# A change to a kernel

A Trainium2 kernel in Tile for eight cores. Each change is traced through the code before it is run; then its result is given, and at the end why.

## The inputs

From the reference program:

~~~python
kernel_name = 'mk_adj_preln_d1_adj_r2_481446'
_drawn_inputs = setup_float32
def setup_float32(seed: int=0):
    np.random.seed(seed)
    _w = jnp.asarray
    def _rec_inputs():
        import jax
        import jax.numpy as jnp
        _gk = jax.random.key(0)
        x = 7.22e-05 + 1 * jax.random.normal(jax.random.fold_in(_gk, 1), (64, 128, 1024), jnp.float32)
        _a = jax.random.bernoulli(jax.random.fold_in(_gk, 2), 0.125, (128, 128))
        _a = jnp.logical_or(_a, jnp.swapaxes(_a, -1, -2))
        _a = jnp.logical_or(_a, jnp.eye(128, dtype=bool))
        _af = _a.astype(jnp.float32)
        _af = _af * jax.random.uniform(jax.random.fold_in(_gk, 3), (128, 128), jnp.float32, 0.05, 0.27663)
        adj = _af
        return (x, adj)
    x, adj = _rec_inputs()
    def _L0_gnn_setup():
        import jax, jax.numpy as jnp
        import numpy as np
        N, B, T = (1024, 16, 128)
        key = jax.random.key(0)
        k1, k2, k3, k4 = jax.random.split(key, 4)
        x = jax.random.normal(k1, (B, T, N), dtype=jnp.float32)
        weight = jax.random.normal(k2, (T, T), dtype=jnp.float32) * (1.0 / np.sqrt(T))
        bias = jax.random.normal(k3, (T,), dtype=jnp.float32) * 0.01
        u = jax.random.uniform(k4, (N * N, 2), dtype=jnp.float32, minval=1e-06, maxval=1.0 - 1e-06)
        gumbel = -jnp.log(-jnp.log(u))
        return {'x': x, 'weight': weight, 'bias': bias, 'gumbel': gumbel}
    _L0_gnn_all = _L0_gnn_setup()
    _L0_gnn_in = {k: v for k, v in _L0_gnn_all.items() if k in ('bias', 'gumbel')}
    del _L0_gnn_all
    return {'x': x, 'adj': adj, 'L0_gnn_bias': _L0_gnn_in['bias'], 'L0_gnn_gumbel': _L0_gnn_in['gumbel']}
def setup_float32(seed=0):
    import zlib
    import numpy as np
    out = dict(_drawn_inputs(seed))
    spreads = {}
    factors = {'L0_gnn_bias': 8.0, 'L0_gnn_gumbel': 3.781}
    for name, (base, spread) in spreads.items():
        noise = np.random.default_rng([zlib.crc32(name.encode()), seed]).standard_normal(out[name].shape)
        drawn = base * np.exp(spread * noise) if base else spread * noise
        out[name] = jnp.asarray(drawn.astype(out[name].dtype))
    for name, factor in factors.items():
        out[name] = (out[name] * factor).astype(out[name].dtype)
    return out
def setup_inputs():
    return {k: jnp.asarray(v).astype(jnp.bfloat16) for k, v in setup_float32(0).items()}
~~~

## The kernel

This version passes the check below.

~~~python
from concourse import mybir
import concourse.bass as bass
from concourse.libnrt import ArmIdentity, get_dma_mask_from_physical
BF = mybir.dt.bfloat16
F32 = mybir.dt.float32
F16 = mybir.dt.float16
OP = mybir.AluOpType
ACT = mybir.ActivationFunctionType
ET = mybir.EngineType
GROUPS = [list(range(8))]
B, T, N, NB, NA = 8, 128, 1024, 8, 4
PACK = 2048.0
ROUND = 1.5 * 2.0 ** 34
def input_shard_spec():
    return {"x": (("core_a", "core_b", "hbm"), None, None)}
def _rank_map():
    table = {}
    for k in range(128):
        arm = ArmIdentity(k, n=128)
        table[arm.logical] = arm.pa
    return table
def kernel(tc, ins, outs):
    nc = tc.nc
    out = outs[0]
    x, wt, bias, gum = ins["x"], ins["adj"], ins["L0_gnn_bias"], ins["L0_gnn_gumbel"]
    phys = _rank_map()
    def pieces(b):
        n = (4, 4, 2, 2, 2, 1, 1, 1)[b]
        return [(i * N // n, (i + 1) * N // n) for i in range(n)]
    def n_sem(bs):
        return sum(len(pieces(b)) for b in bs)
    def links(rs):
        return sum(
            bin(get_dma_mask_from_physical(phys[r].phys, phys[0].phys)).count("1") for r in rs
        )
    ov = out[:, :, :].rearrange("(r b) t n -> b t r n", b=B)
    near_r, far_r, all_r = (1, 4), (4, 8), (1, 8)
    def own(b, lo, hi):
        nc.sync.dma_start(out=out[b][:, lo:hi], in_=xt[b][:, lo:hi])
    def others(oc, sem, slot, b, lo, hi, rr):
        src = slot[:, rr[0] - 1:rr[1] - 1, lo:hi]
        oc.wait_inc(sem, links(range(*rr)), acquire=[src])
        nc.sync.dma_start(out=ov[b][:, rr[0]:rr[1], lo:hi], in_=src)
    def ship(oc, bs, slot, sems, entry):
        for arm in tc.SwitchCoreId([ET.Pool], n=128):
            me = arm.logical % 8
            if me == 0:
                oc.wait_entry_barrier(synchronizes=entry)
                continue
            to = phys[arm.logical - me]
            mask = get_dma_mask_from_physical(arm.pa.phys, to.phys)
            for b in bs:
                for lo, hi in pieces(b):
                    oc.remote_dma(
                        slot(b)[:, me - 1, lo:hi], xt[b][:, lo:hi],
                        remote_sem=sems[b, lo][0 if me < 4 else 1],
                        pid=to.pnc, routing_id=to.rid, dma_engine_mask=mask,
                    )
    keep = tc.sbuf_pool(name="keep", bufs=1)
    keep_p = keep.__enter__()
    psum = tc.psum_pool(name="psum", bufs=4)
    psum_p = psum.__enter__()
    def bank(shape=(128, 512), dt=F32):
        return psum_p.tile(list(shape), dt, name="ps", tag="ps")
    def xbank():
        return psum_p.tile([128, 512], F32, name="px", tag="px")
    xt = [keep_p.tile([128, N], BF, name=f"x{b}") for b in range(B)]
    xw = keep_p.tile([128, NB, B, 128], BF, name="xw")
    wg = [keep_p.tile([128, 8, 256], BF, name=f"wg{q}") for q in range(4)]
    dvg = keep_p.tile([128, 8], F32, name="dvg")
    dbg = keep_p.tile([128, N], BF, name="dbg")
    bias_s = keep_p.tile([128, 1], BF, name="bias_s")
    bias_f = keep_p.tile([128, 1], F32, name="bias_f")
    wk = keep_p.tile([128, N], BF, name="wk")
    ident = keep_p.tile([128, 128], BF, name="ident")
    ones_b = keep_p.tile([128, 128], BF, name="ones_b")
    recv_a = keep_p.tile([128, NA, 7, N], BF, name="recv_a")
    fin_pool = tc.sbuf_pool(name="fin", bufs=2)
    fin = fin_pool.__enter__()
    pro = tc.sbuf_pool(name="pro", bufs=1)
    pro_p = pro.__enter__()
    def sb(name, shape, dt=BF):
        return pro_p.tile(list(shape), dt, name=name)
    part = sb("part", [128, 2, 8, 64])
    e1 = sb("e1", [128, 2, 8, 64])
    xn_own = sb("xn_own", [128, 128])
    xn = sb("xn", [128, 2, 8, 64])
    dp = sb("dp", [128, 8], F32)
    dvb = keep_p.tile([128, 8], BF, name="dvb")
    dpg = sb("dpg", [128, 8, 8], F32)
    pack = ((0, 128), (512, 128), (256, 128), (768, 64), (896, 64))
    g_own = [sb(f"g_own{lo}", [128, n], F16) for lo, n in pack]
    g = [sb(f"g{lo}", [128, 8, n], F16) for lo, n in pack]
    w_s = sb("w_s", [128, 128])
    for b in range(B):
        nc.sync.dma_start(out=xt[b][:], in_=x[b])
    nc.sync.dma_start(out=w_s[:], in_=wt[:, :])
    eps_t = sb("eps_t", [128, 1], F32)
    tiny_t = sb("tiny_t", [128, 1], F32)
    warm = sb("warm", [128, 1], F32)
    nc.vector.memset(eps_t[:], 1e-5)
    nc.vector.memset(tiny_t[:], 1e-30)
    nc.scalar.activation(warm[:], eps_t[:], ACT.Abs_reciprocal_sqrt)
    nident = sb("nident", [128, 128])
    big = sb("big", [128, 128])
    unround_t = sb("unround_t", [128, 1], F32)
    nc.vector.memset(unround_t[:], -ROUND / PACK)
    nc.vector.memset(ones_b[:], 1.0)
    def eye(t, v):
        nc.gpsimd.memset(t, 0.0)
        nc.gpsimd.affine_select(
            out=t, in_=t, pattern=[[-1, 128]], compare_op=OP.not_equal,
            fill=v, base=0, channel_multiplier=1,
        )
    with tc.collective(
        replica_groups=GROUPS,
        shared_outs=[e1[:], xn[:], *[t[:] for t in g], *[w[:] for w in wg], dpg[:], recv_a[:]],
        sems=15 + 4 + n_sem(range(NA)),
    ) as cc:
      with tc.manual_schedule(engines={ET.PE, ET.Activation, ET.DVE, ET.Pool}):
        s = cc.sems
        pid = nc.partition_id()
        grow = sb("grow", [128, N, 2])
        gcol = sb("gcol", [128, NB, 128, 2])
        gv = gum[:, :].rearrange("(i j) c -> i (j c)", j=N)
        gt = gv.rearrange("(m p) f -> p m f", p=128)
        for i in range(2):
            nc.sync.dma_start(
                out=grow[i * 64:i * 64 + 64].rearrange("p j c -> p (j c)"),
                in_=gv[i * 512:i * 512 + 512][bass.ds(pid * 64, 64), :],
            )
        for i in range(2):
            nc.sync.dma_start(
                out=gcol[:, :, i * 64:i * 64 + 64, :].rearrange("p m j c -> p m (j c)"),
                in_=gt[:, :, i * 1024:i * 1024 + 1024][:, :, bass.ds(pid * 128, 128)],
            )
        nc.sync.dma_start(out=bias_s[:], in_=bias[:].rearrange("(p f) -> p f", f=1))
        eye(ident[:], 1.0)
        eye(nident[:], -1.0)
        eye(big[:], PACK)
        h = [sb(f"h{b}", [128, N]) for b in range(B)]
        wb = [sb(f"wb{b}", [128, 128]) for b in range(B)]
        diag = [sb(f"diag{b}", [128, 128]) for b in range(B)]
        spans = ((0, 192), (192, 512), (512, 704), (704, 1024))
        pavg = [bank((128, hi - lo)) for lo, hi in spans]
        negm = sb("negm", [128, B], F32)
        ssq = sb("ssq", [128, B], F32)
        rstd = sb("rstd", [128, B], F32)
        piv = sb("piv", [128, 2, 2], F32)
        stats = sb("stats", [128, 2, 6], F32)
        mv = sb("mv", [128, 2], F32)
        junk_v = sb("junk_v", [128, N])
        junk_a = sb("junk_a", [128, N])
        pend = []
        def owned(t, r):
            return t[:, r * 128:r * 128 + 128]
        def natural(t, lo, hi):
            v = t[:].rearrange("p (r h i) -> p h r i", r=8, h=2)
            return v if hi - lo == N else v[:, lo // 512, lo % 512 // 64:(hi - 1) % 512 // 64 + 1, :]
        def split(ap, n):
            if n == N:
                return ap.rearrange("p (h r i) -> p h r i", h=2, r=8)
            return ap.rearrange("p (r i) -> p r i", i=64)
        def xw_mm(b):
            for c in range(2):
                pxw = xbank()
                for mm in range(4):
                    m = c * 4 + mm
                    nc.tensor.matmul(
                        pxw[:, mm * 128:(mm + 1) * 128], owned(h[b], m), wb[b][:],
                        start=True, stop=True,
                    )
                pend.append((b, c, pxw))
        def xw_evac(n, eng=None):
            for _ in range(n):
                b, c, pxw = pend.pop(0)
                o, i = xw[:, c * 4:c * 4 + 4, b, :], pxw[:].rearrange("p (m o) -> p m o", m=4)
                if eng is nc.vector:
                    nc.vector.tensor_copy(o, i)
                else:
                    nc.scalar.copy(o, i)
        def col(t, b):
            return t[:, b:b + 1]
        def scaled(dst, src, b):
            nc.gpsimd.tensor_tensor(dst, src, col(rstd, b).to_broadcast([128, 128]), OP.mult)
        def total(b):
            nc.vector.tensor_scalar(
                junk_v[:], xt[b][:], -1.0 / N, 0.0, OP.mult, OP.add, accum_out=col(negm, b)
            )
        def square(b, shift):
            nc.scalar.activation(
                junk_a[:], xt[b][:], ACT.Square, bias=shift, accum_out=col(ssq, b)
            )
        def relu(b):
            nc.vector.tensor_scalar(
                natural(h[b], 0, N), split(xt[b][:], N), col(negm, b), 0.0, OP.add, OP.max
            )
        def root(s0, s1):
            nc.scalar.activation(
                rstd[:, s0:s1], ssq[:, s0:s1], ACT.Abs_reciprocal_sqrt, bias=eps_t[:], scale=1.0 / N
            )
        def avg_mm(b, c0=0, c1=4):
            for ps, (lo, hi) in list(zip(pavg, spans))[c0:c1]:
                nc.tensor.matmul(
                    ps[:], diag[b][:], natural(h[b], lo, hi), start=(b == 1), stop=(b == 7)
                )
        d_row = sb("d_row", [128, N], F32)
        def keep_warm(n, src, ps):
            for _ in range(n):
                nc.tensor.matmul(ps[:], ident[:], src, start=True, stop=True)
        keep_warm(12, xt[0][:, 0:512], xbank())
        for b in range(2):
            nc.vector.tensor_scalar(piv[:, 0, b:b + 1], xt[b][:, 0:1], -1.0, None, OP.mult)
            square(b, piv[:, 0, b:b + 1])
            total(b)
            if b == 0:
                nc.gpsimd.tensor_scalar(
                    natural(h[0], 0, N), split(xt[0][:], N), negm[:, 0:1], 0.0, OP.add, OP.max
                )
        nc.vector.tensor_tensor(piv[:, 1, :], piv[:, 0, :], negm[:, 0:2], OP.subtract)
        total(2)
        nc.vector.tensor_tensor(piv[:, 0, :], piv[:, 1, :], piv[:, 1, :], OP.mult)
        relu(1)
        nc.vector.scalar_tensor_tensor(
            ssq[:, 0:2], piv[:, 0, :], -float(N), ssq[:, 0:2], OP.mult, OP.add
        )
        nc.vector.tensor_scalar(ssq[:, 0:2], ssq[:, 0:2], 0.0, None, OP.max)
        total(3)
        square(2, col(negm, 2))
        root(0, 2)
        square(3, col(negm, 3))
        nc.vector.bn_stats(stats[:, 0, :], xt[4][:, 0:512])
        total(5)
        square(5, col(negm, 5))
        nc.vector.bn_stats(stats[:, 1, :], xt[4][:, 512:1024])
        total(6)
        root(2, 4)
        square(6, col(negm, 6))
        nc.vector.bn_aggr(mv[:], stats[:].rearrange("p k f -> p (k f)"))
        relu(2)
        nc.vector.tensor_scalar(col(ssq, 4), mv[:, 1:2], float(N), None, OP.mult)
        nc.vector.tensor_scalar(col(negm, 4), mv[:, 0:1], -1.0, None, OP.mult)
        total(7)
        root(4, 7)
        square(7, col(negm, 7))
        root(7, 8)
        relu(3)
        relu(4)
        relu(5)
        relu(6)
        relu(7)
        nc.vector.tensor_scalar(diag[7][:], ident[:], col(rstd, 7), None, OP.mult)
        for b in range(2):
            scaled(diag[b][:], ident[:], b)
        for b in range(2):
            scaled(wb[b][:], w_s[:], b)
        for b in range(2, 7):
            scaled(diag[b][:], ident[:], b)
        for b in range(2, 5):
            scaled(wb[b][:], w_s[:], b)
        for b in (1, 0):
            avg_mm(b)
        for b in range(2):
            xw_mm(b)
        for b in range(2, 6):
            avg_mm(b)
        for c in range(0, 4, 2):
            avg_mm(6, c, c + 2)
            avg_mm(7, c, c + 2)
        pf = part[:].rearrange("p h s f -> p (h s f)")
        for i, (lo, hi) in enumerate(spans):
            (nc.scalar.copy if i % 2 else nc.vector.tensor_copy)(pf[:, lo:hi], pavg[i][:])
            if i % 2:
                c = i // 2
                inc = cc.remote_dma_broadcast_einops(
                    e1[:, c], part[:, c], remote_sem=s[c], rearrange="R p S f -> S p R f"
                )
                cc.wait_inc(s[c], inc, acquire=[e1[:, c]])
        nc.vector.tensor_tensor(d_row[:], grow[:, :, 1], grow[:, :, 0], OP.subtract)
        thr_row = sb("thr_row", [128, N], F32)
        pts = []
        for c in range(2):
            pt = bank()
            for mm in range(4):
                m = c * 4 + mm
                o = pt[:, mm * 128:(mm + 1) * 128]
                nc.tensor.matmul(o, gcol[:, m, :, 1], ident[:], start=True, stop=False)
                nc.tensor.matmul(o, gcol[:, m, :, 0], nident[:], start=False, stop=True)
            pts.append(pt)
        xw_evac(2)
        def threshold(c):
            sl = slice(c * 512, c * 512 + 512)
            nc.vector.tensor_tensor(thr_row[:, sl], d_row[:, sl], pts[c][:], OP.min)
            ps = slice(c * 64, c * 64 + 64)
            own = thr_row[ps, sl][:, bass.ds(pid * 64, 64)]
            nc.vector.scalar_tensor_tensor(own, ident[ps, ps], -1e30, own, OP.mult, OP.add)
        threshold(0)
        sq = sb("sq", [128, 2, 64])
        nrm = sb("nrm", [128, 2, 64], F32)
        pas = [bank((128, 128)) for _ in range(2)]
        for c in range(2):
            for r in range(8):
                nc.tensor.matmul(
                    pas[c][:, 0:64], ident[:], e1[:, c, r, :], start=(r == 0), stop=(r == 7)
                )
            nc.scalar.activation(sq[:, c], pas[c][:, 0:64], ACT.Square)
        for c in range(2):
            pa, pss = pas[c][:, 0:64], pas[c][:, 64:128]
            nc.tensor.matmul(pss, ones_b[:], sq[:, c], start=True, stop=True)
            nc.scalar.activation(nrm[:, c], pss, ACT.Abs_reciprocal_sqrt, bias=tiny_t[:])
            mine = xn_own[:, c * 64:c * 64 + 64]
            nc.vector.scalar_tensor_tensor(mine, nrm[:, c], 1.0 / 64e-12, pa, OP.min, OP.mult)
            inc = cc.remote_dma_broadcast_einops(
                xn[:, c], mine, remote_sem=s[2 + c], repeat="R p f -> S p R f"
            )
            cc.wait_inc(s[2 + c], inc, acquire=[xn[:, c]])
        threshold(1)
        nc.gpsimd.tensor_copy(bias_f[:], bias_s[:])
        for b in range(5, 8):
            scaled(wb[b][:], w_s[:], b)
        xw_mm(2)
        xw_evac(4)
        pcs = [bank() for _ in range(2)]
        keep_warm(2, h[2][:, 0:512], pcs[0])
        nm_row = sb("nm_row", [128, N])
        adj = sb("adj", [128, N])
        nm_col = sb("nm_col", [128, NB, 128], F16)
        cnt = sb("cnt", [128, 6], F32)
        pks = [bank() for _ in range(2)]
        pns = [xbank() for _ in range(2)]
        def send_g(j):
            lo, n = pack[j]
            pq = pks[j % 2][:, j // 2 * 128:j // 2 * 128 + n]
            for c, w in enumerate((nident, big)):
                nc.tensor.matmul(
                    pq, w[:], natural(nm_row, lo + c * n, lo + c * n + n), start=(c == 0), stop=(c == 1)
                )
            nc.scalar.copy(g_own[j][:], pq)
            inc = cc.remote_dma_broadcast_einops(
                g[j][:], g_own[j][:], remote_sem=s[4 + j], repeat="R p f -> S p R f"
            )
            cc.wait_inc(s[4 + j], inc, acquire=[g[j][:]])
        def turn(c):
            for r in range(4):
                nc.tensor.matmul(
                    pns[c][:, r * 128:r * 128 + 128], owned(nm_row, c * 4 + r), ident[:],
                    start=True, stop=True,
                )
            o, i = nm_col[:, c * 4:c * 4 + 4, :], pns[c][:].rearrange("p (m f) -> p m f", m=4)
            nc.scalar.copy(o, i)
        def cos_mm(c):
            nc.tensor.matmul(
                pcs[c][:], xn_own[:], xn[:, c].rearrange("p r f -> p (r f)"), start=True, stop=True
            )
        cos_mm(0)
        cos_mm(1)
        for j, q in enumerate((0, 2, 1, 3)):
            o = q % 2 * 256
            sl = slice(q * 256, q * 256 + 256)
            nc.vector.scalar_tensor_tensor(
                natural(nm_row, q * 256, q * 256 + 256), split(pcs[q // 2][:, o:o + 256], 256), 1.0,
                split(thr_row[:, sl], 256), OP.mult, OP.is_gt, accum_out=cnt[:, q:q + 1],
            )
            send_g(j)
            if j == 1:
                turn(0)
        turn(1)
        send_g(4)
        xw_mm(3)
        xw_evac(1)
        nc.vector.tensor_reduce(cnt[:, 4:5], cnt[:, 0:4], mybir.AxisListType.X, OP.add)
        nc.vector.tensor_scalar(cnt[:, 5:6], cnt[:, 4:5], 1.0, -1e30, OP.is_le, OP.mult)
        for c in range(2):
            sl = slice(c * 512, c * 512 + 512)
            nc.vector.scalar_tensor_tensor(
                adj[:, sl], pcs[c][:], cnt[:, 5:6], d_row[:, sl], OP.add, OP.is_gt
            )
        sent = iter(s[10:15])
        def send_w(q, lo=0, hi=256):
            sem = next(sent)
            inc = cc.remote_dma_broadcast_einops(
                wg[q][:, :, lo:hi], wk[:, q * 256 + lo:q * 256 + hi], remote_sem=sem, repeat="R p f -> S p R f"
            )
            cc.wait_inc(sem, inc, acquire=[wg[q][:, :, lo:hi]])
        csq = sb("csq", [128, N])
        def weigh(lo, hi, eng=nc.vector):
            eng.tensor_tensor(wk[:, lo:hi], csq[:, lo:hi], adj[:, lo:hi], OP.mult)
        pcn = []
        shapes = ([128, 128], [128, 128], [128, 128], [128, 2, 64])
        second = [sb(f"second{j}", v, F32) for j, v in enumerate(shapes)]
        first_m = [sb(f"first{j}", v, F32) for j, v in enumerate(shapes)]
        def count(j):
            n = pack[j][1]
            pcn.append(bank((128, 128))[:, 0:n])
            for r in range(8):
                nc.tensor.matmul(
                    pcn[j], nm_col[:, r, :], g[j][:, r, :], start=(r == 0), stop=(r == 7)
                )
        def halve(j):
            lo, n = pack[j]
            nc.vector.tensor_scalar(second[j][:], pcn[j], PACK / 4, ROUND, OP.add, OP.add)
            nc.scalar.activation(
                csq[:, lo + n:lo + 2 * n], second[j][:], ACT.Square,
                bias=unround_t[:], scale=1.0 / PACK,
            )
        def other(j):
            lo, n = pack[j]
            nc.vector.scalar_tensor_tensor(
                first_m[j][:], second[j][:], ROUND, pcn[j], OP.subtract, OP.subtract
            )
            nc.scalar.activation(csq[:, lo:lo + n], first_m[j][:], ACT.Square)
        for j in range(3):
            count(j)
            halve(j)
            other(j)
            if j:
                lo = pack[j - 1][0]
                weigh(lo, lo + 256, nc.vector if j == 1 else nc.gpsimd)
                send_w(0) if j == 1 else send_w(2, 0, 160)
        tail = csq[:, 768:1024].rearrange("p (j c f) -> p c j f", j=2, c=2)
        for j in (3, 4):
            count(j)
            nc.vector.tensor_scalar(
                second[3][:, j - 3], pcn[j], PACK / 4, ROUND, OP.add, OP.add
            )
        nc.scalar.activation(
            tail[:, 1], second[3][:], ACT.Square, bias=unround_t[:], scale=1.0 / PACK
        )
        for j in (3, 4):
            nc.vector.scalar_tensor_tensor(
                first_m[3][:, j - 3], second[3][:, j - 3], ROUND, pcn[j], OP.subtract, OP.subtract
            )
        nc.scalar.activation(tail[:, 0], first_m[3][:], ACT.Square)
        weigh(256, 512)
        weigh(768, 1024)
        xw_mm(4)
        keep_warm(3, nm_row[:, 0:512], bank())
        pd0 = bank()
        pd = pd0[:, 0:8]
        for k in range(2 * NB):
            nc.tensor.matmul(
                pd[k // 8 * 64:k // 8 * 64 + 64, k % 8:k % 8 + 1], wk[:, k * 64:k * 64 + 64],
                ones_b[:, 0:1], start=True, stop=True,
            )
        nc.vector.tensor_copy(dp[:], pd)
        inc = cc.remote_dma_broadcast_einops(dpg[:], dp[:], remote_sem=s[9], repeat="R p f -> S p R f")
        cc.wait_inc(s[9], inc, acquire=[dpg[:]])
        send_w(2, 160, 256)
        send_w(1)
        send_w(3)
        xw_mm(5)
        xw_evac(4)
        xw_evac(1, nc.vector)
        xw_mm(6)
        xw_mm(7)
        keep_warm(1, nm_row[:, 0:512], pd0)
        dd = sb("dd", [128, 4, 8], F32)
        nc.vector.tensor_reduce(
            dd[:, 0, :], dpg[:].rearrange("p r k -> p k r"), mybir.AxisListType.X, OP.add
        )
        nc.scalar.activation(dd[:, 2, :], dd[:, 0, :], ACT.Abs_reciprocal_sqrt, bias=tiny_t[:])
        nc.vector.tensor_scalar(dd[:, 3, :], dd[:, 0, :], 1.0, None, OP.min)
        nc.vector.tensor_tensor(dvg[:], dd[:, 2, :], dd[:, 3, :], OP.mult)
        nc.vector.tensor_tensor(dvb[:], dd[:, 2, :], dd[:, 3, :], OP.mult)
        dv7 = sb("dv7", [128, 1], F32)
        nc.gpsimd.tensor_tensor(dv7[:], dd[:, 2, 7:8], dd[:, 3, 7:8], OP.mult)
        nc.gpsimd.tensor_tensor(
            xw[:, 7, 0], xw[:, 7, 0], dv7[:].to_broadcast([128, 128]), OP.mult
        )
        for m in range(5):
            nc.vector.tensor_scalar(xw[:, m, 0], xw[:, m, 0], dvg[:, m:m + 1], None, OP.mult)
        for m in range(5, NB - 1):
            nc.scalar.activation(xw[:, m, 0], xw[:, m, 0], ACT.Copy, scale=dvg[:, m:m + 1])
        def part_mm(po, b, lo, hi, ms=range(8)):
            for q in range(lo // 256, hi // 256):
                for m in ms:
                    nc.tensor.matmul(
                        po[:, q * 256 - lo:q * 256 - lo + 256],
                        xw[:, m, b, :], wg[q][:, m, :],
                        start=(m == ms[0]), stop=(m == ms[-1]),
                    )
        def finish(po, b, lo, hi):
            tmp = fin.tile([128, 512], F32, name="tmp")
            nc.vector.tensor_tensor(
                tmp[:, 0:hi - lo], po[:, 0:hi - lo],
                dbg[:, lo:hi], OP.mult,
            )
            xs = xt[b][:, lo:hi]
            nc.vector.scalar_tensor_tensor(xs, tmp[:, 0:hi - lo], bias_f[:], xs, OP.add, OP.add)
        def cuts(b):
            n = 256 if b < 2 else 512
            return [(lo, lo + n) for lo in range(0, N, n)]
        first = [(0, q * 256, q * 256 + 256) for q in range(4)]
        banks = {}
        dbb = [bank() for _ in range(2)]
        def spread(q):
            c, r0 = q // 2, q % 2 * 4
            for r in range(r0, r0 + 4):
                nc.tensor.matmul(
                    dbb[c][:, r * 64:r * 64 + 64], dvb[:, r:r + 1].to_broadcast([128, 128]),
                    ident[:, c * 64:c * 64 + 64], start=True, stop=True,
                )
        def settle(lo, hi):
            c = lo // 512
            nc.scalar.copy(dbg[:, lo:hi], dbb[c][:, lo - c * 512:hi - c * 512])
        spread(0)
        settle(0, 256)
        for i, p in enumerate(first):
            banks[p] = bank()
            part_mm(banks[p], *p, ms=(0, 5, 1, 7, 2, 6, 3, 4) if i == 0 else range(8))
            finish(banks[p], *p)
            if i == 0:
                for q in range(1, 4):
                    spread(q)
                settle(256, 512)
                settle(512, 1024)
        for b0, b1 in ((1, 2), (2, 4), (4, 8)):
            if b0 == 2:
                xw_evac(4)
            for m in range(NB):
                v = xw[:, m, b0:b1].rearrange("p b o -> p (b o)")
                nc.scalar.activation(v, v, ACT.Copy, scale=dvg[:, m:m + 1])
        for b in range(1, B):
            for i, (lo, hi) in enumerate(cuts(b)):
                po = bank() if b == 1 or i % 2 else xbank()
                part_mm(po, b, lo, hi)
                finish(po, b, lo, hi)
      it = iter(cc.sems[15:])
      sems = {
          (b, lo): [next(it), next(it)] if b == 0 else [next(it)] * 2
          for b in range(NA) for lo, _ in pieces(b)
      }
      ship(cc, range(NA), lambda b: recv_a[:, b], sems, [recv_a[:]])
      with tc.If(pid == 0):
          ps = pieces(0)
          own(0, *ps[0])
          for i, p in enumerate(ps):
              others(cc, sems[0, p[0]][0], recv_a[:, 0], 0, *p, near_r)
              others(cc, sems[0, p[0]][1], recv_a[:, 0], 0, *p, far_r)
              if i < 3:
                  own(0, *ps[i + 1])
          for b in range(1, NA):
              for lo, hi in pieces(b):
                  own(b, lo, hi)
                  others(cc, sems[b, lo][0], recv_a[:, b], b, lo, hi, all_r)
    pro.__exit__(None, None, None)
    rpool = tc.sbuf_pool(name="rpool", bufs=1)
    rp = rpool.__enter__()
    recv_b = rp.tile([128, B - NA, 7, N], BF, name="recv_b")
    rest = range(NA, B)
    with tc.collective(replica_groups=GROUPS, shared_outs=[recv_b[:]], sems=n_sem(rest), stream="out") as oc:
        it = iter(oc.sems)
        sems = {(b, lo): [next(it)] * 2 for b in rest for lo, _ in pieces(b)}
        ship(oc, rest, lambda b: recv_b[:, b - NA], sems, [recv_b[:]])
        with tc.If(pid == 0):
            for b in rest:
                for lo, hi in pieces(b):
                    own(b, lo, hi)
                    others(oc, sems[b, lo][0], recv_b[:, b - NA], b, lo, hi, all_r)
    rpool.__exit__(None, None, None)
    fin_pool.__exit__(None, None, None)
    psum.__exit__(None, None, None)
    keep.__exit__(None, None, None)
~~~

## The check

Each version is built for the chip and then run in the instruction-level simulator with its race detector on. The run must end, and the outputs must be finite and agree with the reference within bounds. A version can fail by a data race, a semaphore race, a deadlock, NaN or inf, wrong values, a read of memory that it has not written, or a refusal by the build. The simulator fills memory that was never written with NaN and refuses most reads of bytes that still belong to an earlier tile. Tile gives a tile its slot at its first write; tiles of one tag take their slots in the order in which the code first writes them, while other ready work may be reordered; a deadlock over slots is found when the kernel is built.

## Change 1, to the kernel above

~~~diff
--- before.py
+++ after.py
@@ -365,16 +365,23 @@
             if j == 1:
                 turn(0)
         turn(1)
+        xw_mm(3)
         send_g(4)
-        xw_mm(3)
         xw_evac(1)
-        nc.vector.tensor_reduce(cnt[:, 4:5], cnt[:, 0:4], mybir.AxisListType.X, OP.add)
-        nc.vector.tensor_scalar(cnt[:, 5:6], cnt[:, 4:5], 1.0, -1e30, OP.is_le, OP.mult)
         for c in range(2):
             sl = slice(c * 512, c * 512 + 512)
-            nc.vector.scalar_tensor_tensor(
-                adj[:, sl], pcs[c][:], cnt[:, 5:6], d_row[:, sl], OP.add, OP.is_gt
-            )
+            nc.vector.tensor_tensor(adj[:, sl], pcs[c][:], d_row[:, sl], OP.is_gt)
+            if c == 0:
+                nc.vector.tensor_reduce(cnt[:, 4:5], cnt[:, 0:4], mybir.AxisListType.X, OP.add)
+        nc.vector.tensor_scalar(cnt[:, 5:6], cnt[:, 4:5], 1.0, None, OP.is_le)
+        alone = sb("alone", [128, 128])
+        nc.gpsimd.tensor_tensor(
+            alone[:], ident[:], cnt[:, 5:6].to_broadcast([128, 128]), OP.mult
+        )
+        for c in range(2):
+            ps = slice(c * 64, c * 64 + 64)
+            me = adj[ps, c * 512:c * 512 + 512][:, bass.ds(pid * 64, 64)]
+            nc.gpsimd.tensor_tensor(me, alone[ps, ps], me, OP.is_lt)
         sent = iter(s[10:15])
         def send_w(q, lo=0, hi=256):
             sem = next(sent)
~~~

### Trace

1. The hunks, in diff order.
 - `xw_mm(3)` moves ahead of `send_g(4)`. It touches the `px` tag, `h[3]`, `wb[3]`, and PE queue order.
 - The two `adj` instructions lose the scalar `cnt[:, 5:6]` and become `nc.vector.tensor_tensor(... OP.is_gt)` on `pcs[c]` and `d_row`. The reduction into `cnt[:, 4:5]` moves between them.
 - `cnt[:, 5:6]` becomes a 0/1 flag, without the factor -1e30, and comes after both comparisons.
 - A new tile `alone` (bf16, [128, 128]) is written on Pool from `ident` and the flag.
 - Two new Pool instructions rewrite, in place, a 64 x 64 block of `adj` at column `c * 512 + pid * 64`.

2. Does the moved `xw_mm(3)` take a `px` slot that is still in use? The tag has four slots. First writes run as follows: the warm tile 1, `xw_mm(0)` tiles 2 and 3, `xw_mm(1)` tiles 4 and 5, `xw_mm(2)` tiles 6 and 7, `turn(0)` tile 8, `turn(1)` tile 9, `xw_mm(3)` tiles 10 and 11. `xw_evac(2)` drains 2 and 3; `xw_evac(4)` drains 4 to 7, all before `turn` in ACT order. Tiles 8 and 9 take slots freed by 4 and 5; tiles 10 and 11 take those of 6 and 7. All the releases sit earlier on ACT than `send_g(4)`, so PE never waits on a later ACT instruction. `turn(1)` still comes before `xw_mm(3)`, so the order of first writes within the tag is unchanged. There is no slot cycle.

3. Are the inputs of `xw_mm(3)` ready? `relu(3)` writes `h[3]` early on DVE. `for b in range(2, 5): scaled(wb[b][:], w_s[:], b)` writes `wb[3]` on Pool before the first average. Both have writers far earlier. `pend` receives (3,0) and (3,1), and the following `xw_evac(1)` pops (3,0), as before. The next evacuations, `xw_evac(4)` and `xw_evac(1, nc.vector)`, pop in the same sequence because no other append moved.

4. `send_g(4)` writes `pks[0][:, 256:320]`, whose slot was taken at `j = 0`. Its group opens with `start=True` and closes with `stop=True`, with no other group open in that bank between the two, since `xw_mm(3)` writes `px` banks. The Trainium skill's page on PSUM says `first_mm` clears bits and not data, so earlier finished columns survive. Only the time of the send shifts; semaphore `s[8]` keeps its single broadcast and wait.

5. `nc.vector.tensor_tensor(adj[:, sl], pcs[c][:], d_row[:, sl], OP.is_gt)`: is this legal with PSUM? The Trainium skill's page on PSUM allows one tensor input from PSUM on VectorE; here `pcs[c]` is the only one and `d_row` is in SBUF. The output is bf16 in SBUF, so the 4-byte PSUM write rule is not met. `d_row` is fully written by the earlier subtraction.

6. Does `pcs` live longer in a way that blocks `count`? The `ps` order is `pavg` 1-4, `pts` 5-6, `pas` 7-8, `pcs` 9-10, `pks` 11-12, then `pcn[0]` as 13. Tile 13 needs a released slot, and `pcs[0]` is last read by the `adj` comparison for `c = 0`. That comparison precedes every `halve` on DVE and needs nothing from `count`. The release no longer even waits for `cnt`. This closes.

7. Who writes `cnt` before its reads? `cnt[:, 0:4]` comes from the four `accum_out` columns q = 0, 2, 1, 3, all earlier on DVE. Column 4 is written after the first comparison and column 5 after the second, from column 4. `tensor_scalar(..., 1.0, None, OP.is_le)` has the same one-operation form as `piv`'s `-1.0, None, OP.mult`. The flag is 1.0 or 0.0 in F32. The single Pool reader comes afterwards, across engines, on a plain tile access that Tile orders.

8. Is the new mask the same function as the old one? Formerly a row with count at most 1 got -1e30 everywhere, so `adj` became 0 across that row. Now only the diagonal is cleared. Could a lonely row keep an off-diagonal 1? `nm_row` compares `pcs` with `thr_row`, which is `min(d_row, pts)`, so `thr_row <= d_row`. Any off-diagonal `pcs > d_row` implies `pcs > thr_row`, which adds to the count. The diagonal threshold has about -1e30 added, so the diagonal always counts 1. Count at most 1 therefore means every off-diagonal of `nm_row` is 0, and hence every off-diagonal of `adj`. Only the diagonal needs clearing. This agrees exactly, because both comparisons read the same F32 `pcs` values.

9. Is the block the diagonal one? `grow` puts global row `i * 512 + pid * 64 + k` on partition `i * 64 + k`. Columns are natural in `d_row`, and `pcs[c]` columns are `r * 64 + f` within half c. The diagonal of partition `c * 64 + k` is column `c * 512 + pid * 64 + k`. For pid 0, c 0: column k. For pid 3, c 1: column 704 + k. For pid 7, c 1: 960 + k, ending at 1023. `adj[ps, c * 512:c * 512 + 512][:, bass.ds(pid * 64, 64)]` names these, matching `own` in `threshold`, and stays in bounds.

10. Operand order of `is_lt`: the result is `alone < me`. With alone 0 and me 0 it is 0; alone 0, me 1 gives 1; alone 1, me 0 gives 0; alone 1, me 1 gives 0. That is me and not alone. `alone[ps, ps]` holds the flag at its local diagonal and 0 elsewhere, all 128 x 128 written since `ident` is full. The values are exact in bf16.

11. Are the Pool forms legal? The `alone` product has bf16 times a broadcast F32 column into bf16, the form `scaled` uses on Pool. The comparison reads two SBUF bf16 blocks, both starting at partition 0 or 64, and writes SBUF; no PSUM is touched. In-place, each element is read and written at the same address. The Trainium skill does not list which ALU comparisons Pool accepts for two tensors, so a build refusal stays a small residue. `pid` as an offset is used on DVE and in sync DMAs; Pool use is new, though `tc.If(pid == 0)` uses `pid` outside those two engines as well.

12. Does Pool read bytes that another Pool core wrote? The Trainium skill's page on GPSIMD warns of stale reads across the eight cores. Core k writes `alone` on partitions 16k to 16k+15 and the second instruction reads the same partitions there, so the data stays on one core; Tile's dependency covers it besides.

13. Are the later reads of `adj` ordered after the Pool rewrite? `weigh(0, 256)` on DVE at j = 1, `weigh(512, 768)` on Pool, then `weigh(256, 512)` and `weigh(768, 1024)` on DVE all follow in code. Tile records the write-then-read pair on the tile `adj`. The offset is run-time, so the tracker must cover the whole 512-column range; the symbolic slice leaves no fixed narrower range to record. Cross-engine use of such a range is the newest pattern here. Can the wait cycle? Pool's new instructions need only `cnt` and `adj` from other engines, both before any `halve` on DVE. If Pool also holds the waits for `g`, peers' sends precede these lines on every core, so none waits on them.

14. Space: `alone` adds 256 bytes per partition. `keep` holds about 108 KiB, `fin` 4 KiB, `pro` about 70 KiB, total near 182 KiB against 208 KiB usable. There is ample room.

15. Weighing: no fault was found on any schedule. The riskiest new access is the Pool in-place write of `adj` at a run-time column, read next by DVE in `weigh`; the data dependency on `adj[:, lo:hi]` in `weigh` closes it. The small residue is the Pool `is_lt` form. The forecast is a pass.

Verdict before the run: it passes the check (chance of passing: 87 in 100).

### Result

The version was refused by the build.

~~~text
AssertionError: tensor_tensor on nc.gpsimd: is_lt with in0 dt.bfloat16, in1 dt.bfloat16 and out dt.bfloat16 has no Pool-engine datapath: with a floating-point out the Pool engine runs only pow, or add, subtract and mult on floating-point inputs (neuron-cc: NCC_IBIR766 "the Pool engine only supports pow/add/subtract/mult for float TensorTensor", or NCC_IXCG966 / NCC_IXCG083 when in0 is a 32- or 64-bit integer); use nc.vector.tensor_tensor
~~~

## Trying a fix

The message names a `tensor_tensor` on `nc.gpsimd` with `is_lt`, both inputs and the output bf16. Step 11 left this form open as a residue. In a `tensor_tensor` with a floating-point output, Pool runs only `pow`, or `add`, `subtract` and `mult` on floating-point inputs. The line `nc.gpsimd.tensor_tensor(me, alone[ps, ps], me, OP.is_lt)`, new in the change, is the only printed Pool `tensor_tensor` that compares; the `alone` product and `scaled` use `mult`. Both passes of its loop have the fault. A repair has to supply the same function, `me` and not `alone`, on an engine that has the comparison. A Pool `subtract` of `alone` from `me` would leave -1 where `alone` is 1 and `me` is 0. VectorE keeps the operands and needs one word changed.

~~~diff
--- before.py
+++ after.py
@@ -382,5 +382,5 @@
             ps = slice(c * 64, c * 64 + 64)
             me = adj[ps, c * 512:c * 512 + 512][:, bass.ds(pid * 64, 64)]
-            nc.gpsimd.tensor_tensor(me, alone[ps, ps], me, OP.is_lt)
+            nc.vector.tensor_tensor(me, alone[ps, ps], me, OP.is_lt)
         sent = iter(s[10:15])
         def send_w(q, lo=0, hi=256):
~~~

The refused comparison leaves Pool in both passes, and the `alone` product that stays there is a `mult`. DVE now waits for Pool's `alone`, which needs only `ident` and `cnt[:, 5:6]`, written earlier on DVE, so no cycle arises. Both inputs start at partition 0 or 64 together. A block at `bass.ds(pid * 64, 64)` rewritten in place on DVE already occurs in `threshold`. No tile is added. A later fault hidden by the refusal is the remaining risk, and it looks small. Chance of passing: 90 in 100.

The patched version passed the check.

The run confirms that moving the `is_lt` line to `nc.vector` cures the fault for the check; the patched version was not run on a chip. It gives up part of the change: both diagonal rewrites leave Pool, and DVE waits there for `alone`. The cause's "has to supply the same function ... on an engine that has the comparison" is too strict: a Pool `mult` of `me` by one minus `alone` gives the same values. No other place needs mending.

## Why change 1 failed

The deciding rule comes from the build's message: which ALU operations Pool has for two tensors depends on the dtypes, and a floating-point output leaves no comparison among them. `alone` and `adj` are both made by `sb` with its default dtype, BF. Before the change these lines were safe because both writes of `adj` were comparisons on `nc.vector`, and Pool only read `adj`, in a product in `weigh`.

On a chip. The build refuses this version, so no program exists and nothing reaches a chip.

The trace in hindsight. Step 11 went wrong. It reached the right place but left the refusal as "a small residue", and step 15 then forecast a pass. It checked memory, start partitions and dtypes, and took the ALU operation as acceptable without support. Step 10 proved only that `is_lt` yields the right truth table.

The printed code gave a warning. Every `nc.gpsimd.tensor_tensor` in the passing kernel uses `OP.mult` (`scaled`, the `weigh` call on Pool, `dv7`, the `xw[:, 7, 0]` update), while every comparison between two tensors stands on `nc.vector`. That pattern does not prove the rule, which the message supplies.

Step 12 is also false for `c = 1`, though the build did not turn on it. The Q7 cores of a Pool compute instruction are counted from the start partition of its operand. In the Pool instruction that starts at partition 64, core 0 would read partitions 64 to 79 of `alone`, which core 4 wrote. The data does not stay on one core there, and only a wait or an explicit drain between the two instructions protects the read. In the patched version VectorE does the read, and the dependency on `alone` is one between engines.

To carry over. When a change introduces a two-tensor operation on Pool, check the ALU operation itself against the engine, together with the output dtype: with a floating-point output, a comparison such as `is_lt` is refused, while a `mult` of floating-point inputs by a 0/1 mask is among the operations that Pool runs.
